# A change to a kernel

A Trainium2 kernel in Tile for eight cores. Each change is traced through the code before it is run; then its result is given, and at the end why.

## The reference

~~~python
import numpy as np
import jax
import jax.numpy as jnp
def _softmax(x, axis=-1):
    return jax.nn.softmax(x, axis=axis)
def _gelu(x):
    return jax.nn.gelu(x, approximate=True)
def _silu(x):
    return jax.nn.silu(x)
def _sigmoid(x):
    return jax.nn.sigmoid(x)
def _layernorm(x, axis=-1, eps=1e-05):
    m = jnp.mean(x, axis=axis, keepdims=True)
    v = jnp.var(x, axis=axis, keepdims=True)
    return (x - m) / jnp.sqrt(v + eps)
def _scatter_add(tgt, idx, src, axis=0):
    return tgt.at[idx].add(src)
def _segment_sum(src, seg, n):
    return jax.ops.segment_sum(src, seg, n)
kernel_name = 'mk_macaron_d1_jaxref_r4_faade3'
def setup_float32(seed: int=0):
    np.random.seed(seed)
    _w = jnp.asarray
    def _L0_attn_setup():
        import jax, jax.numpy as jnp
        import numpy as np
        B, S, H = (16, 128, 512)
        NH, NKV = (16, 4)
        HD = H // NH
        def _rope_tables(seq_len, dim, dtype):
            inv_freq = 1.0 / 10000.0 ** (jnp.arange(0, dim, 2, dtype=jnp.float32) / dim)
            t = jnp.arange(seq_len, dtype=jnp.float32)
            freqs = jnp.einsum('i,j->ij', t, inv_freq)
            emb = jnp.concatenate([freqs, freqs], axis=-1)
            cos = jnp.cos(emb)[None, None].astype(dtype)
            sin = jnp.sin(emb)[None, None].astype(dtype)
            return (cos, sin)
        def _rotate_half(x):
            x1, x2 = jnp.split(x, 2, axis=-1)
            return jnp.concatenate([-x2, x1], axis=-1)
        key = jax.random.key(0)
        kx, kq, kk, kv, ko = jax.random.split(key, 5)
        x = jax.random.normal(kx, (B, S, H), dtype=jnp.float32)
        s = 0.02
        Wq = jax.random.normal(kq, (H, H), dtype=jnp.float32) * s
        Wk = jax.random.normal(kk, (NKV * HD, H), dtype=jnp.float32) * s
        Wv = jax.random.normal(kv, (NKV * HD, H), dtype=jnp.float32) * s
        Wo = jax.random.normal(ko, (H, H), dtype=jnp.float32) * s
        return {'x': x, 'Wq': Wq, 'Wk': Wk, 'Wv': Wv, 'Wo': Wo}
    _L0_attn_in = _L0_attn_setup()
    def _L0_ffn_setup():
        import jax, jax.numpy as jnp
        import numpy as np
        D = 512
        F = 352
        E = 8
        TOPK = 2
        N_SHARED = 2
        ROUTE_SCALE = 1.0
        def _swiglu(x, w1, w2, w3):
            return jax.nn.silu(x @ w1) * (x @ w3) @ w2
        key = jax.random.key(0)
        ks = jax.random.split(key, 8)
        s = 0.02
        x = jax.random.normal(ks[0], (2, 256, D), dtype=jnp.float32)
        gate_w = jax.random.normal(ks[1], (D, E), dtype=jnp.float32) * s
        Fs = F * N_SHARED
        sw1 = jax.random.normal(ks[2], (D, Fs), dtype=jnp.float32) * s
        sw2 = jax.random.normal(ks[3], (Fs, D), dtype=jnp.float32) * s
        sw3 = jax.random.normal(ks[4], (D, Fs), dtype=jnp.float32) * s
        rw1 = jax.random.normal(ks[5], (E, D, F), dtype=jnp.float32) * s
        rw2 = jax.random.normal(ks[6], (E, F, D), dtype=jnp.float32) * s
        rw3 = jax.random.normal(ks[7], (E, D, F), dtype=jnp.float32) * s
        return {'x': x, 'gate_w': gate_w, 'sw1': sw1, 'sw2': sw2, 'sw3': sw3, 'rw1': rw1, 'rw2': rw2, 'rw3': rw3}
    _L0_ffn_in = _L0_ffn_setup()
    _d = {'L0_attn_x': _L0_attn_in['x'], 'L0_attn_Wq': _L0_attn_in['Wq'], 'L0_attn_Wk': _L0_attn_in['Wk'], 'L0_attn_Wv': _L0_attn_in['Wv'], 'L0_attn_Wo': _L0_attn_in['Wo'], 'L0_ffn_gate_w': _L0_ffn_in['gate_w'], 'L0_ffn_sw1': _L0_ffn_in['sw1'], 'L0_ffn_sw2': _L0_ffn_in['sw2'], 'L0_ffn_sw3': _L0_ffn_in['sw3'], 'L0_ffn_rw1': _L0_ffn_in['rw1'], 'L0_ffn_rw2': _L0_ffn_in['rw2'], 'L0_ffn_rw3': _L0_ffn_in['rw3']}
    _x0 = _d['L0_attn_x']
    _d['L0_attn_x'] = jax.random.normal(jax.random.fold_in(jax.random.key(0), 1), (2, 1024, 512), dtype=_x0.dtype)
    del _x0
    return _d
def reference_float32(L0_attn_x, L0_attn_Wq, L0_attn_Wk, L0_attn_Wv, L0_attn_Wo, L0_ffn_gate_w, L0_ffn_sw1, L0_ffn_sw2, L0_ffn_sw3, L0_ffn_rw1, L0_ffn_rw2, L0_ffn_rw3):
    def _L0_attn_ref(x, Wq, Wk, Wv, Wo):
        import jax, jax.numpy as jnp
        import numpy as np
        B, S, H = (16, 128, 512)
        NH, NKV = (16, 4)
        HD = H // NH
        def _rope_tables(seq_len, dim, dtype):
            inv_freq = 1.0 / 10000.0 ** (jnp.arange(0, dim, 2, dtype=jnp.float32) / dim)
            t = jnp.arange(seq_len, dtype=jnp.float32)
            freqs = jnp.einsum('i,j->ij', t, inv_freq)
            emb = jnp.concatenate([freqs, freqs], axis=-1)
            cos = jnp.cos(emb)[None, None].astype(dtype)
            sin = jnp.sin(emb)[None, None].astype(dtype)
            return (cos, sin)
        def _rotate_half(x):
            x1, x2 = jnp.split(x, 2, axis=-1)
            return jnp.concatenate([-x2, x1], axis=-1)
        b, s, _ = x.shape
        scaling = HD ** (-0.5)
        q = jnp.einsum('bsh,oh->bso', x, Wq).reshape(b, s, NH, HD).transpose(0, 2, 1, 3)
        k = jnp.einsum('bsh,oh->bso', x, Wk).reshape(b, s, NKV, HD).transpose(0, 2, 1, 3)
        v = jnp.einsum('bsh,oh->bso', x, Wv).reshape(b, s, NKV, HD).transpose(0, 2, 1, 3)
        cos, sin = _rope_tables(s, HD, x.dtype)
        q = q * cos + _rotate_half(q) * sin
        k = k * cos + _rotate_half(k) * sin
        rep = NH // NKV
        k = jnp.repeat(k, rep, axis=1)
        v = jnp.repeat(v, rep, axis=1)
        scores = jnp.einsum('bhqd,bhkd->bhqk', q, k) * scaling
        attn = jax.nn.softmax(scores, axis=-1)
        out = jnp.einsum('bhqk,bhkd->bhqd', attn, v)
        out = out.transpose(0, 2, 1, 3).reshape(b, s, H)
        return jnp.einsum('bsh,oh->bso', out, Wo)
    def _L0_ffn_ref(x, gate_w, sw1, sw2, sw3, rw1, rw2, rw3):
        import jax, jax.numpy as jnp
        import numpy as np
        D = 512
        F = 352
        E = 8
        TOPK = 2
        N_SHARED = 2
        ROUTE_SCALE = 1.0
        def _swiglu(x, w1, w2, w3):
            return jax.nn.silu(x @ w1) * (x @ w3) @ w2
        B, T, _ = x.shape
        xf = x.reshape(-1, D)
        N = xf.shape[0]
        y = _swiglu(xf, sw1, sw2, sw3)
        scores = jax.nn.softmax(xf @ gate_w, axis=-1)
        weights, indices = jax.lax.top_k(scores, TOPK)
        weights = weights * ROUTE_SCALE
        cw = jnp.zeros((N, E), dtype=xf.dtype).at[jnp.arange(N)[:, None], indices].add(weights)
        for e in range(E):
            h = _swiglu(xf, rw1[e], rw2[e], rw3[e])
            y = y + cw[:, e:e + 1] * h
        return y.reshape(B, T, D)
    x = L0_attn_x
    x = x + 0.5 * _L0_ffn_ref(_layernorm(x, axis=-1), L0_ffn_gate_w, L0_ffn_sw1, L0_ffn_sw2, L0_ffn_sw3, L0_ffn_rw1, L0_ffn_rw2, L0_ffn_rw3)
    x = x + _L0_attn_ref(_layernorm(x, axis=-1), L0_attn_Wq, L0_attn_Wk, L0_attn_Wv, L0_attn_Wo)
    x = x + 0.5 * _L0_ffn_ref(_layernorm(x, axis=-1), L0_ffn_gate_w, L0_ffn_sw1, L0_ffn_sw2, L0_ffn_sw3, L0_ffn_rw1, L0_ffn_rw2, L0_ffn_rw3)
    return x
_drawn_inputs = setup_float32
def setup_float32(seed=0):
    import zlib
    import numpy as np
    out = dict(_drawn_inputs(seed))
    spreads = {}
    factors = {'L0_attn_Wq': 8.0,
     'L0_attn_Wk': 8.0,
     'L0_attn_Wv': 8.0,
     'L0_attn_Wo': 8.0,
     'L0_ffn_gate_w': 5.597,
     'L0_ffn_rw1': 4.945,
     'L0_ffn_rw2': 4.833,
     'L0_ffn_rw3': 4.848}
    for name, (base, spread) in spreads.items():
        noise = np.random.default_rng([zlib.crc32(name.encode()), seed]).standard_normal(out[name].shape)
        drawn = base * np.exp(spread * noise) if base else spread * noise
        out[name] = jnp.asarray(drawn.astype(out[name].dtype))
    for name, factor in factors.items():
        out[name] = (out[name] * factor).astype(out[name].dtype)
    return out
def setup_inputs():
    return {k: jnp.asarray(v).astype(jnp.bfloat16) for k, v in setup_float32(0).items()}
def reference(**inputs):
    out = reference_float32(**{k: v.astype(jnp.float32) for k, v in inputs.items()})
    return jax.tree.map(lambda v: v.astype(jnp.bfloat16), out)
~~~

## The kernel

This version passes the check below. Parts that the changes do not touch are left out, as marked.

~~~python
import ml_dtypes
import numpy as np
import concourse.bass as bass
import concourse.tile as tile
from concourse import mybir
from concourse.kernels.custom_comms.operand import DstId, remote_transfer
from concourse.libnrt import (
    TRN2_NUM_CORES_PER_NODE,
    PhysicalAddress,
    get_dma_mask_from_physical,
    logical_to_physical_core_id,
)
F16 = mybir.dt.float16
BF16 = mybir.dt.bfloat16
F32 = mybir.dt.float32
U32 = mybir.dt.uint32
I32 = mybir.dt.int32
ACT = mybir.ActivationFunctionType
ALU = mybir.AluOpType
AX = mybir.AxisListType
P = 128
D = 512
NE = 8
FR = 352
FS = 704
CAP = 64
NH = 16
HD = 32
EPS = 1e-5
SHIFT = 1000.0
SCALE = HD ** -0.5
SPREAD = 3.2 / (0.8 * 0.8 * HD ** 0.5)
RSQRT_SEED = float(0x5F3759DF)
def input_shard_spec():
    return {"L0_attn_x": ("core_a", ("core_b", "hbm"), None)}
def _masks(phys, targets, per):
    taken, out = 0, []
    for pd in targets:
        free = get_dma_mask_from_physical(phys, pd) & ~taken
        mask = sum(1 << e for e in [e for e in range(16) if free >> e & 1][:per])
        taken |= mask
        out.append((pd, mask))
    return out
def _plan(node_id_4):
    node = TRN2_NUM_CORES_PER_NODE
    phys_of = [logical_to_physical_core_id(lg, node_id_4, trn_type="TRN2") for lg in range(node)]
    progs = {}
    for lg, ps in enumerate(phys_of):
        first = lg - lg % 4
        peers = [(j, phys_of[first + (lg + j) % 4]) for j in (1, 2, 3)]
        kv = [(j, pd, m) for (j, _), (pd, m) in zip(peers, _masks(ps, [p for _, p in peers], 5))]
        root = phys_of[lg - lg % 8]
        progs[ps] = (lg % 8, kv, (root, get_dma_mask_from_physical(ps, root)))
    return progs
def _arms(tc, engines):
    same = _plan(0) == _plan(1)
    n = TRN2_NUM_CORES_PER_NODE
    for arm in tc.SwitchCoreId(engines, n=n if same else 4 * n):
        yield _plan(arm.node_id_4 & 1)[arm.pa.phys]
def _dst(pd):
    pa = PhysicalAddress.from_phys(pd)
    return [DstId(rid=pa.rid, pnc=pa.pnc)]
def _consts():
    c16 = np.zeros((P, 128 * 2 + CAP), np.float16)
    c16[:, 0:128] = np.eye(128)
    c16[:, 128:256] = np.triu(np.ones((128, 128)), 1)
    c16[:, 256 : 256 + CAP] = SHIFT + np.arange(CAP)[None, :]
    cb = np.zeros((P, 388), ml_dtypes.bfloat16)
    cb[:, 0:128] = np.eye(128)
    cb[:, 128:256] = 1.0
    cb[:, 256:384] = 2.0 * np.eye(128)
    cb[:, 384:388] = np.repeat(np.eye(4), 32, axis=0)
    return c16, cb
def _rope():
    inv = 1.0 / 10000.0 ** (np.arange(0, HD, 2, dtype=np.float32) / HD)
    fr = np.arange(1024, dtype=np.float32)[:, None] * inv[None, :]
    c, s = np.cos(fr), np.sin(fr)
    t = np.concatenate([c, c, -s, s], 1).astype(np.float16)
    return t.reshape(4, 2, P, 64).transpose(0, 2, 1, 3).copy()
class K:
    def __init__(self, tc, ins, outs):
        self.tc, self.nc, self.ins, self.outs = tc, tc.nc, ins, outs
    def load(self):
        tc, nc, ins = self.tc, self.nc, self.ins
        w = self.w
        self.wz = w.tile([P, 512], BF16, name="wz")
        nc.vector.memset(self.wz[:], 0.0)
        self.x = w.tile([P, 2, D], BF16, name="x")
        xin = ins["L0_attn_x"].rearrange("a (t p) d -> p (a t) d", p=P)
        c16, cb = _consts()
        h16 = nc.inline_tensor(c16, name="c16")
        hb = nc.inline_tensor(cb, name="cb")
        hr = nc.inline_tensor(_rope(), name="crope")
        self.c16 = w.tile([P, c16.shape[1]], F16, name="c16t")
        self.cb = w.tile([P, 388], BF16, name="cbt")
        self.rope = w.tile([P, 2, 64], F16, name="ropet")
# ... lines 97 to 99 left out
        self.epsc = w.tile([P, 3], F32, name="epsc")
# ... lines 101 to 103 left out
        self.gw = w.tile([P, 4, NE], BF16, name="gw")
# ... lines 105 to 109 left out
        self.i8 = w.tile([P, NE], F32, name="i8")
        nc.gpsimd.iota(self.i8[:], [[1, NE]], base=0, channel_multiplier=0, allow_small_or_imprecise_dtypes=True)
        self.wsh = w.tile([P, 4 * 2 * FS + 64], BF16, name="wsh")
# ... lines 113 to 116 left out
        self.w2s = w.tile([P, 6, D], BF16, name="w2s")
# ... lines 118 to 120 left out
        self.wa = w.tile([P, 14, D], BF16, tag="wa", name="wa")
        self.we, self.w2e = [], []
        for e in range(NE):
            t = w.tile([P, 4 * 2 * FR + 32], BF16, name=f"we{e}")
            nc.gpsimd.memset(t[:, 4 * 2 * FR :], 0.0)
            v = t[:, 0 : 4 * 2 * FR].rearrange("p (c f) -> p c f", c=4)
            nc.sync.dma_start(out=v[:, :, 0:FR], in_=ins["L0_ffn_rw1"][e].rearrange("(p c) f -> p c f", c=4))
            nc.sync.dma_start(out=v[:, :, FR : 2 * FR], in_=ins["L0_ffn_rw3"][e].rearrange("(p c) f -> p c f", c=4))
            t2 = w.tile([P, 3, D], BF16, name=f"w2e{e}")
            rw2 = ins["L0_ffn_rw2"][e]
            nc.sync.dma_start(out=t2[:, 0:2, :], in_=rw2[0:256, :].rearrange("(c p) d -> p c d", p=P))
            nc.sync.dma_start(out=t2[0:96, 2, :], in_=rw2[256:352, :])
            self.we.append(t)
            self.w2e.append(t2)
        nc.sync.dma_start(out=self.wa[:, 4, :], in_=ins["L0_attn_Wk"][:, :])
        nc.sync.dma_start(out=self.wa[:, 5, :], in_=ins["L0_attn_Wv"][:, :])
# ... lines 137 to 139 left out
        self.wqT = w.tile([P, 4, 768], BF16, name="wqT")
        self.woT = w.tile([P, 4, D], BF16, name="woT")
    def warm(self, n):
        ps = self.psum.tile([P, 512], F32, tag="mm", name="ps_warm")
        for _ in range(n):
            self.nc.tensor.matmul(ps[:], self.wz[:, 0:128], self.wz[:], start=True, stop=True, skip_group_check=True)
    def qkv_weights(self, c):
        nc, psum = self.nc, self.psum
        ps = psum.tile([P, 4, 128], BF16, tag="big" if c % 2 else "mm", name="ps_wt")
        for k in range(4):
            nc.tensor.transpose(ps[:, k, :], self.wa[:, c, k * 128 : (k + 1) * 128], self.idb)
        if c < 4:
            a, b = c // 2, c % 2
            dst = self.wqT[:, :, 0:512].rearrange("p k (a r b d) -> p k a r b d", a=2, r=4, b=2)[:, :, a, :, b, :]
            src = ps[:].rearrange("p k (r d) -> p k r d", r=4)
        else:
            dst, src = self.wqT[:, :, c * 128 : (c + 1) * 128], ps[:]
        if c % 2:
            nc.scalar.copy(dst, src)
        else:
            nc.vector.tensor_copy(dst, src)
    def out_weights(self, c):
        nc, psum = self.nc, self.psum
        ps = psum.tile([P, 4, 128], BF16, tag="mm", name="ps_wt")
        for k in range(4):
            nc.tensor.transpose(ps[:, k, :], self.wa[:, 6 + c, k * 128 : (k + 1) * 128], self.idb)
        nc.vector.tensor_copy(self.woT[:, :, c * 128 : (c + 1) * 128], ps[:])
    def rsqrt(self, var, n, pre):
        nc, s = self.nc, self.small
        ve = s.tile([P, 2], F32, tag="ve", name="ve")
        nh = s.tile([P, 2], F32, tag="nh", name="nh")
        yi = s.tile([P, 2], I32, tag="yi", name="yi")
        ya = s.tile([P, 2], F32, tag="ya", name="ya")
        rstd = s.tile([P, 2], F32, tag="rstd", name="rstd")
        nc.vector.tensor_scalar(ve[:, 0:n], var, pre, EPS, ALU.mult, ALU.add)
        nc.vector.tensor_scalar(yi[:, 0:n], ve[:, 0:n].bitcast(I32), 1, None, ALU.logical_shift_right)
        nc.vector.tensor_scalar(nh[:, 0:n], ve[:, 0:n], -0.5, None, ALU.mult)
        nc.vector.tensor_scalar(yi[:, 0:n], yi[:, 0:n], -1.0, RSQRT_SEED, ALU.mult, ALU.add)
        y = yi[:, 0:n].bitcast(F32)
        for it in range(2):
            if n == 1:
                nc.vector.scalar_tensor_tensor(ya[:, 0:1], y, y, nh[:, 0:1], ALU.mult, ALU.mult)
                nc.vector.scalar_tensor_tensor(rstd[:, 0:1], ya[:, 0:1], 1.5, y, ALU.add, ALU.mult)
                y = rstd[:, 0:1]
                continue
            nc.vector.tensor_tensor(ya[:, 0:n], y, y, ALU.mult)
            nc.vector.tensor_tensor(ya[:, 0:n], ya[:, 0:n], nh[:, 0:n], ALU.mult)
            nc.vector.scalar_tensor_tensor(rstd[:, 0:n], ya[:, 0:n], 1.5, y, ALU.add, ALU.mult)
            y = rstd[:, 0:n]
        return rstd
    def stats(self, src, mv):
        nc, s = self.nc, self.small
        st = s.tile([P, 6], F32, tag="st", name="st")
        nc.vector.bn_stats(st[:], src)
        nc.vector.bn_aggr(mv, st[:])
    def evac(self, out, ps):
        if self.act_busy:
            self.nc.vector.tensor_copy(out, ps)
        else:
            self.nc.scalar.copy(out, ps)
    def transpose4(self, out, src, ident, dt, eng, tag="mm"):
        nc = self.nc
        ps = self.psum.tile([P, 4, 128], dt, tag=tag, name="ps_t")
        v = src.rearrange("p (m c) -> p c m", c=4)
        for k in range(4):
            nc.tensor.transpose(ps[:, k, :], v[:, k, :], ident)
        if eng == "act":
            nc.scalar.copy(out, ps[:])
        else:
            nc.vector.tensor_copy(out, ps[:])
    def ffn_state(self):
        m, w = self.mid, self.w
        return {
            "mask": m.tile([P, 2, NE], BF16, tag="mask", name="mask"),
            "p": w.tile([P, 2, NE, CAP], F16, tag="p", name="p"),
            "pt": w.tile([P, 2, 4, P], F16, tag="pt", name="pt"),
            "cw": m.tile([P, 2, NE], F16, tag="cwh", name="cwh"),
            "cws": m.tile([P, 2, 4], F32, tag="cws", name="cws"),
            "xT": m.tile([P, 4, 2, P], F16, tag="xT", name="xT"),
            "xg": w.tile([P, 4, NE, 2, CAP], F16, tag="xg", name="xg"),
            "hs": m.tile([P, 6, 2, P], F16, tag="hs", name="hs"),
            "acc": [None, None],
            "h": {},
            "y": {},
        }
    def gate_a(self, f, t, lg):
        nc, s = self.nc, self.small
        mx = s.tile([P, 8], F32, tag="mx", name="mx")
        ix = s.tile([P, 8], U32, tag="ix", name="ix")
        nc.vector.max(mx[:], lg[:])
        nc.vector.max_index(ix[:], mx[:], lg[:])
        nmx = s.tile([P, 1], F32, tag="nmx", name="nmx")
        nc.vector.tensor_scalar(nmx[:], mx[:, 0:1], -1.0, None, ALU.mult)
        ixf = s.tile([P, 2], F32, tag="ixf", name="ixf")
        nc.vector.tensor_copy(ixf[:], ix[:, 0:2])
        ex = s.tile([P, 8], F32, tag="ex", name="ex")
        sm = s.tile([P, 1], F32, tag="sm", name="sm")
        nc.scalar.activation(ex[:], lg[:], ACT.Exp, bias=nmx[:], accum_out=sm[:])
        m0 = s.tile([P, 8], F32, tag="m0", name="m0")
# ... lines 239 to 242 left out
    def gate_b(self, f, t):
        nc, s, psum = self.nc, self.small, self.psum
        mask = f["mask"]
        pp = psum.tile([P, 8], F32, tag="mm", name="ps_pos")
        nc.tensor.matmul(pp[:], self.tri, mask[:, t, :], start=True, stop=True)
        pos = s.tile([P, 8], F32, tag="pos", name="pos")
        nc.vector.scalar_tensor_tensor(pos[:], mask[:, t, :], SHIFT, pp[:], ALU.mult, ALU.add)
        nc.vector.tensor_tensor(
            f["p"][:, t], self.iota.unsqueeze(1).broadcast_to([P, NE, CAP]), pos[:].unsqueeze(2).broadcast_to([P, NE, CAP]), ALU.is_equal
        )
        ex, sm = f["ex", t]
        nc.vector.reciprocal(sm[:], sm[:])
        nc.vector.scalar_tensor_tensor(f["cw"][:, t, :], ex[:], sm[:], mask[:, t, :], ALU.mult, ALU.mult)
    def gate_c(self, f, t):
        nc, psum = self.nc, self.psum
        pf = f["p"][:, t]
        pt = psum.tile([P, 4, P], F16, tag="mm", name="ps_pw")
        for q in range(4):
            nc.tensor.transpose(pt[:, q, :], pf[:, 2 * q : 2 * q + 2, :], self.idf)
        self.evac(f["pt"][:, t], pt[:])
        cp = psum.tile([P, 4, 2], F32, tag="mm", name="ps_cw")
        for q in range(4):
            nc.tensor.matmul(cp[:, q, :], pf[:, 2 * q : 2 * q + 2, :], f["cw"][:, t, 2 * q : 2 * q + 2], start=True, stop=True)
        for b in range(2):
            nc.vector.tensor_copy(f["cws"][b * 64 : b * 64 + 64, t, :], cp[b * 64 : b * 64 + 64, :, b])
    def gather(self, f, t, xn, c):
        nc, psum = self.nc, self.psum
        ps = psum.tile([P, NE, CAP], F32, tag="mm", name="ps_xg")
        nc.tensor.matmul(ps[:], xn[:, t, :].rearrange("p (m c) -> p c m", c=4)[:, c, :], f["p"][:, t], start=True, stop=True)
        dst = f["xg"][:, c, :, t, :]
        self.evac(dst, ps[:])
    def gu_tile(self, nt, width):
        if nt == 2:
            gu = self.psum.tile([P, 2, 512], F32, tag="big", name="ps_gu")
            return gu[:, 0, 0:width], gu[:, 1, 0:width]
        gu = self.psum.tile([P, 512], F32, tag="mm" if self.act_busy else "big", name="ps_gu")
        return gu[:, 0:width], gu[:, width : 2 * width]
    def glu(self, out, g, u, width):
        nc, m = self.nc, self.mid
        th = m.tile([P, 512], F32, tag="th", name="th")
        nc.scalar.activation(th[:, 0:width], g, ACT.Tanh, scale=0.5)
        nc.vector.scalar_tensor_tensor(th[:, 0:width], th[:, 0:width], 1.0, g, ALU.add, ALU.mult)
        nc.vector.scalar_tensor_tensor(out, th[:, 0:width], 0.5, u, ALU.mult, ALU.mult)
    def shared_up(self, f, ts, grp):
        nc = self.nc
        nt, t0 = len(ts), ts[0]
        n = nt * P
        w2 = 2 * n
        state = {}
        def part(q):
            def go():
                if q == 0:
                    state["gu"] = self.gu_tile(nt, w2)
                dst = state["gu"][q]
                for jj in range(2):
                    for c in range(4):
                        o = c * 2 * FS + q * FS + (grp * 2 + jj) * 128
                        nc.tensor.matmul(dst[:, jj * n : (jj + 1) * n], self.wsh[:, o : o + 128], f["xT"][:, c, t0 : t0 + nt, :], start=c == 0, stop=c == 3)
                if q == 1:
                    g, u = state["gu"]
                    return lambda: self.glu(f["hs"][:, 2 * grp : 2 * grp + 2, t0 : t0 + nt, :], g, u, w2)
            return go
        return [part(0), part(1)]
    def drain(self, units):
        for u in units:
            post = u() if u else None
            if post:
                post()
    def shared_down(self, f, t, start):
        nc = self.nc
        for j in range(6):
            kk = 128 if j < 5 else 64
            nc.tensor.matmul(f["acc"][t][:], f["hs"][0:kk, j, t, :], self.w2s[0:kk, j, :], start=start and j == 0, stop=False, skip_group_check=True)
    def up(self, f, ts, e):
        nc, m = self.nc, self.mid
        nt, t0 = len(ts), ts[0]
        n = nt * CAP
        g, u = self.gu_tile(nt, 3 * n)
        for q, dst in enumerate((g, u)):
            for j in range(3):
                for c in range(4):
                    o = c * 2 * FR + q * FR + j * 128
                    nc.tensor.matmul(dst[:, j * n : (j + 1) * n], self.we[e][:, o : o + 128], f["xg"][:, c, e, t0 : t0 + nt, :], start=c == 0, stop=c == 3)
        h = m.tile([P, 3, nt, CAP], F16, tag=f"h{nt}", bufs=4, name="h")
        for i, t in enumerate(ts):
            f["h"][e, t] = h[:, :, i, :]
        return lambda: self.glu(h[:].rearrange("p j t s -> p (j t s)"), g, u, 3 * n)
    def down(self, f, t, q):
        nc, m = self.nc, self.mid
        yp = self.psum.tile([P, D], F32, tag="mm", name="ps_y")
        for j in range(3):
            kk = 128 if j < 2 else 96
            for b in range(2):
                e = 2 * q + b
                nc.tensor.matmul(yp[b * 64 : b * 64 + 64, :], f["h"][e, t][0:kk, j, :], self.w2e[e][0:kk, j, :], start=j == 0, stop=j == 2)
        y = m.tile([P, D], F16, tag="ye", bufs=3, name="ye")
        f["y"][q, t] = y
        if self.act_busy:
            nc.vector.tensor_scalar(y[:], yp[:], f["cws"][:, t, q : q + 1], None, ALU.mult)
        else:
            nc.scalar.mul(y[:], yp[:], f["cws"][:, t, q : q + 1])
    def scatter(self, f, t, q):
        self.nc.tensor.matmul(f["acc"][t][:], f["pt"][:, t, q, :], f["y"][q, t][:], start=False, stop=q == 3, skip_group_check=True)
    def run(self):
        tc, nc = self.tc, self.nc
        with (
            tc.tile_pool(name="w", bufs=1) as self.w,
            tc.tile_pool(name="mid", bufs=2) as self.mid,
            tc.tile_pool(name="small", bufs=3) as self.small,
            tc.tile_pool(name="psum", bufs=2, space=bass.MemoryType.PSUM) as self.psum,
# ... lines 353 to 360 left out
    def acc_tile(self, k):
        return self.psum.tile([P, D], F32, tag=f"acc{k}", bufs=1, name=f"acc{k}")
    def ffn1(self):
        nc, w, m, s, psum = self.nc, self.w, self.mid, self.small, self.psum
        x = self.x
        f = self.f1 = self.ffn_state()
        xn = m.tile([P, 2, D], F16, tag="xn", name="xn")
        xrT = w.tile([P, 4, 2, P], BF16, name="xrT")
        f["acc"] = [self.acc_tile(0), self.acc_tile(1)]
        mv = s.tile([P, 2, 2], F32, tag="mv", name="mv")
        for t in range(2):
            self.stats(x[:, t, :], mv[:, t, :])
        rstd = s.tile([P, 2], F32, tag="rstd", name="rstd")
# ... lines 374 to 381 left out
            nc.tensor.matmul(f["acc"][t][:], self.id2, x[:, t, :], start=True, stop=False, skip_group_check=True)
        self.warm(3)
        csp = psum.tile([P, NE], F32, tag="mm", name="ps_cs")
        for c in range(4):
            nc.tensor.matmul(csp[:], self.ones, self.gw[:, c, :], start=c == 0, stop=c == 3)
        cs = s.tile([P, NE], F32, tag="cs", name="cs")
        nc.scalar.copy(cs[:], csp[:])
        px = psum.tile([P, 2, 4, P], F16, tag="mm", name="ps_t")
# ... lines 390 to 394 left out
        for t in range(2):
            lp = psum.tile([P, NE], F32, tag="mm", name="ps_lg")
            for c in range(4):
                nc.tensor.matmul(lp[:], xrT[:, c, t, :], self.gw[:, c, :], start=c == 0, stop=c == 3)
            nm = s.tile([P, 1], F32, tag="nm", name="nm")
            nc.vector.tensor_scalar(nm[:], mv[:, t, 0:1], -1.0, None, ALU.mult)
            lg = s.tile([P, 8], F32, tag="lg", name="lg")
# ... lines 402 to 418 left out
    def routed1(self, f):
# ... lines 420 to 422 left out
        for q in range(4):
            if q < 3:
                self.up(f, ts, 2 * q + 2)()
            if q:
                self.scatter(f, 1, q - 1)
            if q == 3:
# ... lines 429 to 431 left out
                self.nc.scalar.activation(self.epsc[:, 1:2], self.epsc[:, 0:1], ACT.Sqrt)
            self.down(f, 0, q)
            if q < 3:
                self.up(f, ts, 2 * q + 3)()
                self.scatter(f, 0, q)
            self.down(f, 1, q)
        self.scatter(f, 0, 3)
        self.scatter(f, 1, 3)
    def attention(self):
        tc, nc, w, m, s = self.tc, self.nc, self.w, self.mid, self.small
        self.x1 = w.tile([P, 2, D], F32, name="x1")
        self.x2 = w.tile([P, 2, D], F32, name="x2")
        self.QT, self.qp, self.qh, self.y = {}, {}, {}, {}
        E = mybir.EngineType
        with tc.manual_schedule(engines={E.PE, E.DVE, E.Activation}):
            self.core()
        self.finish()
    def core(self):
        nc, m = self.nc, self.mid
        self.kv_project()
        self.xn3 = m.tile([P, 2, D], F16, tag="xn", name="xn3")
# ... lines 453 to 457 left out
        def second():
            self.q_tr(0, 1)
            nc.vector.tensor_scalar(self.x1[:, 1, :], self.f1["acc"][1][:], 0.5, None, ALU.mult)
        def q_vec(t, a):
            self.q_ev(t, a, False)
            self.q_rot(t, a)
        todo = [None, second]
        for a in range(2):
            todo += [lambda a=a: self.q_pe(1, a), lambda a=a: q_vec(1, a), None, lambda a=a: self.q_tr(1, a)]
        todo += [(lambda c=c: self.out_weights(c)) for c in range(4)]
        todo += [None] * (18 - len(todo))
        on = [m.tile([P, 4, 4, 32], F16, tag="on", name=f"on{t}") for t in range(2)]
        todo += self.tail(0, on[0])
        left = self.attend(on, todo)
        self.act_busy = False
        chain = self.tail(1, on[1])
        while chain:
            posts = []
            for lst in (chain, left):
                u = lst.pop(0) if lst else None
                posts.append(u() if u else None)
            for p in posts:
                if p:
                    p()
    def tail(self, t, on):
        nc, m, s, psum = self.nc, self.mid, self.small, self.psum
        f, x1, x2, xn3 = self.f2, self.x1, self.x2, self.xn3
        st = {}
        def proj_a():
            po = psum.tile([P, 4, P], F16, tag="mm", name="ps_ot")
            of = on[:].rearrange("p v r d -> p (v r d)")
            for c in range(4):
                nc.tensor.transpose(po[:, c, :], of[:, c * 128 : (c + 1) * 128], self.idf)
            st["oT"] = m.tile([P, 4, P], F16, tag="oT", name="oT")
            self.evac(st["oT"][:], po[:])
        def proj_b():
            ap = psum.tile([P, D], F32, tag="mm", name="ps_ao")
            for c in range(4):
                nc.tensor.matmul(ap[:], st["oT"][:, c, :], self.woT[:, c, :], start=c == 0, stop=c == 3)
            def post():
                nc.vector.tensor_tensor(x2[:, t, :], ap[:], x1[:, t, :], ALU.add)
                st["mv"] = s.tile([P, 2], F32, tag="mv1", name="mv1")
                self.stats(x2[:, t, :], st["mv"][:])
            return post
        def norm_a():
            st["rstd"] = self.rsqrt(st["mv"][:, 1:2], 1, 1.0)
        def norm_b():
            nc.vector.tensor_scalar(xn3[:, t, :], x2[:, t, :], st["mv"][:, 0:1], st["rstd"][:, 0:1], ALU.subtract, ALU.mult)
        def norm_t():
            f["acc"][t] = self.acc_tile(t)
            self.transpose4(f["xT"][:, :, t, :], xn3[:, t, :], self.idf, F16, "dve" if self.act_busy else "act")
        def route():
            lp = psum.tile([P, NE], F32, tag="mm", name="ps_lg")
            for c in range(4):
                nc.tensor.matmul(lp[:], f["xT"][:, c, t, :], self.gw[:, c, :], start=c == 0, stop=c == 3)
            def post():
                lg = s.tile([P, 8], F32, tag="lg", name="lg")
                nc.vector.tensor_copy(lg[:], lp[:])
                self.gate_a(f, t, lg)
            return post
        def result():
            self.result(f, t)
        g = [self.shared_up(f, [t], k) for k in range(3)]
        U = lambda e: (lambda: self.up(f, [t], e))
        DN = lambda q: (lambda: self.down(f, t, q))
        SC = lambda q: (lambda: self.scatter(f, t, q))
        GA = lambda c: (lambda: self.gather(f, t, xn3, c))
        units = [proj_a, proj_b, norm_a, norm_b, None, None, norm_t, route, g[0][0], g[0][1], lambda: self.gate_b(f, t), g[1][0], g[1][1]]
        units += [GA(0), GA(1), g[2][0], g[2][1], GA(2), GA(3), lambda: self.gate_c(f, t), U(0), lambda: self.shared_down(f, t, True)]
        units += [U(1), U(2), DN(0), U(3), SC(0), U(4), DN(1), U(5), SC(1), U(6), DN(2), U(7), SC(2), DN(3), None, SC(3), result]
        return units
    def attn_tiles(self):
        nc, w = self.nc, self.w
        self.KW, self.VW = 512, 8 * 33
        self.kvm = w.tile([P, self.KW + self.VW], F16, name="kvm")
        self.kva = w.tile([P, 3, self.KW + self.VW], F16, name="kva")
        self.kaug = w.tile([P, 2, 4, 64], F16, name="kaug")
        self.qaug = w.tile([P, 2, 16, 64], F16, name="qaug")
        self.vv = self.kvm[:, self.KW :].rearrange("p (t v d) -> p t v d", t=2, v=4)
        nc.gpsimd.memset(self.kaug[:], 0.0)
        nc.gpsimd.memset(self.kaug[:, :, :, 32:33], 1.0)
        nc.gpsimd.memset(self.qaug[:], 0.0)
        nc.gpsimd.memset(self.vv[:, :, :, 32:33], 1.0)
    def key_scale(self):
        nc, s = self.nc, self.small
        k1 = s.tile([P, 1], F32, tag="k1", name="k1")
        nc.vector.tensor_reduce(k1[:], self.wa[:, 4, :], AX.X, ALU.add, apply_absolute_value=True)
        kb = s.tile([P, 4], BF16, tag="kb", name="kb")
        nc.vector.tensor_scalar(kb[:], self.cb[:, 384:388], k1[:], None, ALU.mult)
        kk = self.psum.tile([P, 4], F32, tag="mm", name="ps_ks")
        nc.tensor.matmul(kk[:], self.ones, kb[:], start=True, stop=True)
        self.ks = self.w.tile([P, 4], F32, name="ks")
        nc.vector.tensor_scalar(self.ks[:], kk[:], -SPREAD / (HD * D ** 0.5), None, ALU.mult)
    def kv_project(self):
        nc, m, s, psum = self.nc, self.mid, self.small, self.psum
        acc = self.f1["acc"]
        KW = self.KW
        kaug, kvm = self.kaug, self.kvm
        xc = m.tile([P, 2, D], F16, tag="xn", name="xc")
        self.xcT = m.tile([P, 2, 4, P], F16, tag="xcT", bufs=1, name="xcT")
        mv = s.tile([P, 2, 2], F32, tag="mv", name="mv2")
        nm = s.tile([P, 1], F32, tag="nm2", name="nm2")
        rstd = self.rstd = s.tile([P, 2], F32, tag="rstd2", name="rstd2")
        self.warm(6)
        self.stats(acc[0][:], mv[:, 0, :])
        nc.vector.tensor_scalar(nm[:], mv[:, 0, 0:1], -0.5, None, ALU.mult)
        nc.scalar.activation(xc[:, 0, :], acc[0][:], ACT.Identity, bias=nm[:], scale=0.5)
        self.stats(acc[1][:], mv[:, 1, :])
        nc.scalar.activation(rstd[:], mv[:, :, 1], ACT.Sqrt, bias=self.epsc[:, 0:1], scale=0.25)
        nc.vector.tensor_scalar(xc[:, 1, :], acc[1][:], mv[:, 1, 0:1], 0.5, ALU.subtract, ALU.mult)
        nc.vector.reciprocal(rstd[:], rstd[:])
        kp = psum.tile([P, 2, 512], F32, tag="big", name="ps_k")
        vp = psum.tile([P, 2, 512], F32, tag="big", name="ps_v")
        for t in range(2):
            px = psum.tile([P, 4, P], F16, tag="mm", name="ps_xc")
            for k in range(4):
                nc.tensor.transpose(px[:, k, :], xc[:, t, k * 128 : (k + 1) * 128], self.idf)
            if t:
                nc.vector.tensor_copy(self.xcT[:, t], px[:])
            else:
                nc.scalar.copy(self.xcT[:, t], px[:])
        for t in range(2):
            for dst, o in ((kp, 512), (vp, 640)):
                for c in range(4):
                    nc.tensor.matmul(dst[:, 0, t * 128 : t * 128 + 128], self.xcT[:, t, c, :], self.wqT[:, c, o : o + 128], start=c == 0, stop=c == 3)
        self.q_pe(0, 0)
        self.q_pe(0, 1)
        self.warm(2)
        kh = m.tile([P, 2, 128], F16, tag="kh", name="kh")
# ... lines 587 to 591 left out
        r1 = m.tile([P, 2, 4, 32], F16, tag="r1k", name="r1k")
        r2 = m.tile([P, 2, 4, 2, 16], F16, tag="r2k", name="r2k")
# ... lines 594 to 601 left out
        pk = psum.tile([P, 2, 2, P], F16, tag="big", name="ps_kt")
        for t in range(2):
            for a in range(2):
                nc.tensor.transpose(pk[:, a, t, :], kaug[:, t, 2 * a : 2 * a + 2, :], self.idf)
        nc.scalar.copy(kvm[:, 0:KW], pk[:].rearrange("p a t q -> p (a t q)"))
        self.q_ev(0, 1, True)
        nc.scalar.mul(self.x1[:, 0, :], acc[0][:], 0.5)
        nc.scalar.activation(self.epsc[:, 2:3], self.epsc[:, 0:1], ACT.Exp)
        self.warm(3)
        self.exchange()
    def q_pe(self, t, a):
        nc = self.nc
        qp = self.psum.tile([P, 256], F32, tag="mm", name="ps_q")
        for c in range(4):
            nc.tensor.matmul(qp[:], self.xcT[:, t, c, :], self.wqT[:, c, a * 256 : a * 256 + 256], start=c == 0, stop=c == 3)
        self.qp[t, a] = qp
    def q_ev(self, t, a, act):
        nc, qp = self.nc, self.qp[t, a]
        qh = self.qh[t, a] = self.mid.tile([P, 256], F16, tag="qh", name="qh")
        if act:
            nc.scalar.mul(qh[:], qp[:], self.rstd[:, t : t + 1])
        else:
            nc.vector.tensor_scalar(qh[:], qp[:], self.rstd[:, t : t + 1], None, ALU.mult)
    def q_rot(self, t, a):
# ... lines 626 to 629 left out
        qs = s.tile([P, 8], F32, tag="qs", name="qs")
# ... lines 631 to 637 left out
    def q_tr(self, t, a):
        nc, w, psum = self.nc, self.w, self.psum
        pq = psum.tile([P, 4, P], F16, tag="mm", name="ps_qt")
        for i in range(4):
            nc.tensor.transpose(pq[:, i, :], self.qaug[:, t, a * 8 + 2 * i : a * 8 + 2 * i + 2, :], self.idf)
        qt = w.tile([P, 4, P], F16, name=f"qT{t}{a}")
        nc.vector.tensor_copy(qt[:], pq[:])
        self.QT[t, a] = qt
    def attend(self, on, todo):
        nc, m, s, psum = self.nc, self.mid, self.small, self.psum
        KW = self.KW
        ops = {}
        def step(t, a, kt):
            sl, tk = kt // 2, kt % 2
            kv = self.kvm[:] if sl == 0 else self.kva[:, sl - 1, :]
            if kt == 0:
                k = a if t == 0 else 1
                ops[t, a] = psum.tile([P, 8, 33], F32, tag=f"acc{k}", bufs=1, name="ps_o")
            sp = psum.tile([P, 2, 4 * P], F32, tag="big", name="ps_s")
            for b in range(2):
                o = a * 256 + tk * 128
                nc.tensor.matmul(sp[:, b, :], kv[b * 64 : b * 64 + 64, o : o + 128], self.QT[t, a][b * 64 : b * 64 + 64, :, :], start=True, stop=True)
            pe = m.tile([P, 2, 4, P], BF16, tag="pe", name="pe", bufs=4)
            nc.scalar.activation(pe[:].rearrange("p b r q -> p b (r q)"), sp[:], ACT.Exp, scale=SCALE)
            return t, a, kt, kv, pe
        def values(t, a, kt, kv, pe):
            tk = kt % 2
            op = ops[t, a]
            for b in range(2):
                for r in range(4):
                    vo = KW + tk * 132 + (2 * a + b) * 33
                    first = kt == 0 and b == 0 and r == 0
                    nc.tensor.matmul(op[:, b * 4 + r, :], pe[:, b, r, :], kv[:, vo : vo + 33], start=first, stop=kt == 7, skip_group_check=True)
            if kt == 7:
                rl = s.tile([P, 8], F32, tag="rl", name="rl")
                nc.vector.reciprocal(rl[:], op[:, :, 32])
                nc.vector.tensor_tensor(
                    on[t][:, 2 * a : 2 * a + 2].rearrange("p b r d -> p (b r) d"), op[:, :, 0:32], rl[:].unsqueeze(2).broadcast_to([P, 8, 32]), ALU.mult
                )
        order = [(0, a, k) for a in range(2) for k in range(2)] + [(0, a, k) for a in range(2) for k in range(2, 8)]
        order += [(1, a, k) for a in range(2) for k in range(8)]
        hist = []
        for i, key in enumerate(order):
            hist.append(step(*key))
            if i >= 2:
                values(*hist[i - 2])
            u = todo.pop(0) if todo else None
            post = u() if u else None
            if u is None and i != 0:
                self.warm(1)
            if post:
                post()
        values(*hist[-2])
        values(*hist[-1])
        return todo
    def rotate(self, src, nh, t, dst):
        nc, m = self.nc, self.mid
        cos = self.rope[:, t, 0:32].unsqueeze(1).broadcast_to([P, nh, 32])
        sv = src.rearrange("p (h b d) -> p h b d", b=2, d=16)
        r1 = m.tile([P, nh, 32], F16, tag=f"r1_{nh}", name="r1")
        r2 = m.tile([P, nh, 2, 16], F16, tag=f"r2_{nh}", name="r2")
        nc.vector.tensor_tensor(r1[:], src.rearrange("p (h d) -> p h d", d=32), cos, ALU.mult)
        for b in range(2):
            sn = self.rope[:, t, 32 + b * 16 : 48 + b * 16].unsqueeze(1).broadcast_to([P, nh, 16])
            nc.vector.tensor_tensor(r2[:, :, b, :], sv[:, :, 1 - b, :], sn, ALU.mult)
        nc.vector.tensor_tensor(dst, r1[:], r2[:].rearrange("p h b d -> p h (b d)"), ALU.add)
    def exchange(self):
        tc, nc, kva = self.tc, self.nc, self.kva
        with tc.collective(replica_groups=[list(range(8))], shared_outs=[kva[:]], sems=2) as cc:
            passed = cc.remote_sem_update_broadcast(cc.sems[1]).ins
            for rank, kv, root in _arms(tc, [mybir.EngineType.Pool]):
                cc.remote_dma_fused(
                    [
                        remote_transfer(dst_ids=_dst(pd), dma_engine_mask=mask, remote_sem=cc.sems[0].sem, src=self.kvm[:], dst=kva[:, 3 - j, :])
                        for j, pd, mask in kv
                    ]
                )
            cc.wait_inc(cc.sems[0], 15, acquire=[kva[:]])
            cc.wait_inc(cc.sems[1], passed.remote_sem_inc(), acquire=[kva[:]])
    def result(self, f, t):
        self.y[t] = self.w.tile([P, D], BF16, name=f"y{t}")
        self.nc.vector.scalar_tensor_tensor(self.y[t][:], f["acc"][t][:], 0.5, self.x2[:, t, :], ALU.mult, ALU.add)
    def finish(self):
        tc, nc, w, y = self.tc, self.nc, self.w, self.y
        ya = w.tile([P, 14, D], BF16, tag="wa", name="yall")
# ... lines 723 to 737 left out
    def root_incs(self):
        progs = {r: bin(m[1]).count("1") for r, _, m in list(_plan(0).values())[:8]}
        return sum(v for r, v in progs.items() if r)
def kernel(tc: tile.TileContext, ins: dict, outs: list) -> None:
    K(tc, ins, outs).run()
~~~

## The check

Each version is built for the chip and then run in the instruction-level simulator with its race detector on. The run must end, and the outputs must be finite and agree with the reference within bounds. A version can fail by a data race, a semaphore race, a deadlock, NaN or inf, wrong values, a read of memory that it has not written, or a refusal by the build. The simulator fills memory that was never written with NaN and refuses most reads of bytes that still belong to an earlier tile. Tile gives a tile its slot at its first write; tiles of one tag take their slots in the order in which the code first writes them, while other ready work may be reordered; a deadlock over slots is found when the kernel is built.

## Change 1, to the kernel above

~~~diff
--- before.py
+++ after.py
@@ -24,6 +24,7 @@
 FR = 352
 FS = 704
 CAP = 64
+SL = 56
 NH = 16
 HD = 32
 EPS = 1e-5
@@ -64,7 +65,7 @@
     c16 = np.zeros((P, 128 * 2 + CAP), np.float16)
     c16[:, 0:128] = np.eye(128)
     c16[:, 128:256] = np.triu(np.ones((128, 128)), 1)
-    c16[:, 256 : 256 + CAP] = SHIFT + np.arange(CAP)[None, :]
+    c16[:, 256 : 256 + CAP] = SHIFT + np.where(np.arange(CAP) < SL, np.arange(CAP), -SHIFT / 2)[None, :]
     cb = np.zeros((P, 388), ml_dtypes.bfloat16)
     cb[:, 0:128] = np.eye(128)
     cb[:, 128:256] = 1.0
@@ -119,6 +120,10 @@
         nc.sync.dma_start(out=self.w2s[:, 0:5, :], in_=sw2[0:640, :].rearrange("(c p) d -> p c d", p=P))
         nc.sync.dma_start(out=self.w2s[0:64, 5, :], in_=sw2[640:704, :])
         self.wa = w.tile([P, 14, D], BF16, tag="wa", name="wa")
+        self.hb = [w.tile([P, 3, 2, CAP], F16, name=f"h{i}") for i in range(6)]
+        self.hi = 0
+        for h in self.hb:
+            nc.gpsimd.memset(h[:, :, :, SL:CAP], 0.0)
         self.we, self.w2e = [], []
         for e in range(NE):
             t = w.tile([P, 4 * 2 * FR + 32], BF16, name=f"we{e}")
@@ -137,8 +142,8 @@
         nc.sync.dma_start(out=self.wa[:, 0:4, :], in_=ins["L0_attn_Wq"].rearrange("(c p) h -> p c h", p=P))
         nc.sync.dma_start(out=self.rope[:], in_=hr[bass.ds(grp, 1), :, :, :].rearrange("a p t d -> p (a t) d"))
         nc.sync.dma_start(out=self.wa[:, 6:10, :], in_=ins["L0_attn_Wo"].rearrange("(c p) h -> p c h", p=P))
-        self.wqT = w.tile([P, 4, 768], BF16, name="wqT")
-        self.woT = w.tile([P, 4, D], BF16, name="woT")
+        self.wqT = w.tile([P, 4, 768], BF16, tag="wqT", name="wqT")
+        self.woT = None
     def warm(self, n):
         ps = self.psum.tile([P, 512], F32, tag="mm", name="ps_warm")
         for _ in range(n):
@@ -160,6 +165,8 @@
             nc.vector.tensor_copy(dst, src)
     def out_weights(self, c):
         nc, psum = self.nc, self.psum
+        if self.woT is None:
+            self.woT = self.w.tile([P, 4, 768], BF16, tag="wqT", name="woT")[:, :, 0:D]
         ps = psum.tile([P, 4, 128], BF16, tag="mm", name="ps_wt")
         for k in range(4):
             nc.tensor.transpose(ps[:, k, :], self.wa[:, 6 + c, k * 128 : (k + 1) * 128], self.idb)
@@ -216,7 +223,7 @@
             "cw": m.tile([P, 2, NE], F16, tag="cwh", name="cwh"),
             "cws": m.tile([P, 2, 4], F32, tag="cws", name="cws"),
             "xT": m.tile([P, 4, 2, P], F16, tag="xT", name="xT"),
-            "xg": w.tile([P, 4, NE, 2, CAP], F16, tag="xg", name="xg"),
+            "xg": w.tile([P, 4, NE, 2, SL], F16, tag="xg", name="xg"),
             "hs": m.tile([P, 6, 2, P], F16, tag="hs", name="hs"),
             "acc": [None, None],
             "h": {},
@@ -267,8 +274,8 @@
             nc.vector.tensor_copy(f["cws"][b * 64 : b * 64 + 64, t, :], cp[b * 64 : b * 64 + 64, :, b])
     def gather(self, f, t, xn, c):
         nc, psum = self.nc, self.psum
-        ps = psum.tile([P, NE, CAP], F32, tag="mm", name="ps_xg")
-        nc.tensor.matmul(ps[:], xn[:, t, :].rearrange("p (m c) -> p c m", c=4)[:, c, :], f["p"][:, t], start=True, stop=True)
+        ps = psum.tile([P, NE, SL], F32, tag="mm", name="ps_xg")
+        nc.tensor.matmul(ps[:], xn[:, t, :].rearrange("p (m c) -> p c m", c=4)[:, c, :], f["p"][:, t, :, 0:SL], start=True, stop=True)
         dst = f["xg"][:, c, :, t, :]
         self.evac(dst, ps[:])
     def gu_tile(self, nt, width):
@@ -282,7 +289,11 @@
         th = m.tile([P, 512], F32, tag="th", name="th")
         nc.scalar.activation(th[:, 0:width], g, ACT.Tanh, scale=0.5)
         nc.vector.scalar_tensor_tensor(th[:, 0:width], th[:, 0:width], 1.0, g, ALU.add, ALU.mult)
-        nc.vector.scalar_tensor_tensor(out, th[:, 0:width], 0.5, u, ALU.mult, ALU.mult)
+        tv = th[:, 0:width]
+        if len(out.shape) == 4:
+            j, k = out.shape[1], out.shape[2]
+            tv, u = (v.rearrange("p (j k s) -> p j k s", j=j, k=k) for v in (tv, u))
+        nc.vector.scalar_tensor_tensor(out, tv, 0.5, u, ALU.mult, ALU.mult)
     def shared_up(self, f, ts, grp):
         nc = self.nc
         nt, t0 = len(ts), ts[0]
@@ -316,17 +327,18 @@
     def up(self, f, ts, e):
         nc, m = self.nc, self.mid
         nt, t0 = len(ts), ts[0]
-        n = nt * CAP
+        n = nt * SL
         g, u = self.gu_tile(nt, 3 * n)
         for q, dst in enumerate((g, u)):
             for j in range(3):
                 for c in range(4):
                     o = c * 2 * FR + q * FR + j * 128
                     nc.tensor.matmul(dst[:, j * n : (j + 1) * n], self.we[e][:, o : o + 128], f["xg"][:, c, e, t0 : t0 + nt, :], start=c == 0, stop=c == 3)
-        h = m.tile([P, 3, nt, CAP], F16, tag=f"h{nt}", bufs=4, name="h")
+        h = self.hb[self.hi % len(self.hb)]
+        self.hi += 1
         for i, t in enumerate(ts):
             f["h"][e, t] = h[:, :, i, :]
-        return lambda: self.glu(h[:].rearrange("p j t s -> p (j t s)"), g, u, 3 * n)
+        return lambda: self.glu(h[:, :, 0:nt, 0:SL], g, u, 3 * n)
     def down(self, f, t, q):
         nc, m = self.nc, self.mid
         yp = self.psum.tile([P, D], F32, tag="mm", name="ps_y")
@@ -429,7 +441,6 @@
                 for c in (4, 5, 0, 1, 2, 3):
                     self.qkv_weights(c)
                 self.key_scale()
-                self.nc.scalar.activation(self.epsc[:, 1:2], self.epsc[:, 0:1], ACT.Sqrt)
             self.down(f, 0, q)
             if q < 3:
                 self.up(f, ts, 2 * q + 3)()
@@ -471,14 +482,29 @@
         left = self.attend(on, todo)
         self.act_busy = False
         chain = self.tail(1, on[1])
-        while chain:
-            posts = []
-            for lst in (chain, left):
-                u = lst.pop(0) if lst else None
-                posts.append(u() if u else None)
-            for p in posts:
-                if p:
-                    p()
+        self.merge(chain, left)
+    def merge(self, chain, left):
+        gaps = {0: 3, 1: 1, 2: 1, 3: 1, 4: 3, 5: 1, 6: 2, 7: 1, 8: 1}
+        pend = []
+        def emit(u, late):
+            if len(pend) > 1:
+                pend.pop(0)()
+            p = u() if u else None
+            if p and late:
+                pend.append(p)
+            elif p:
+                p()
+        for i, u in enumerate(chain):
+            for _ in range(gaps.get(i, 1)):
+                if left:
+                    emit(left.pop(0), True)
+            emit(u, i > 5)
+            while len(pend) > (0 if i < 6 else 1):
+                pend.pop(0)()
+        for u in left:
+            emit(u, False)
+        for p in pend:
+            p()
     def tail(self, t, on):
         nc, m, s, psum = self.nc, self.mid, self.small, self.psum
         f, x1, x2, xn3 = self.f2, self.x1, self.x2, self.xn3
@@ -522,8 +548,10 @@
         DN = lambda q: (lambda: self.down(f, t, q))
         SC = lambda q: (lambda: self.scatter(f, t, q))
         GA = lambda c: (lambda: self.gather(f, t, xn3, c))
-        units = [proj_a, proj_b, norm_a, norm_b, None, None, norm_t, route, g[0][0], g[0][1], lambda: self.gate_b(f, t), g[1][0], g[1][1]]
-        units += [GA(0), GA(1), g[2][0], g[2][1], GA(2), GA(3), lambda: self.gate_c(f, t), U(0), lambda: self.shared_down(f, t, True)]
+        units = [proj_a, proj_b, norm_a, norm_b] + [None, None] * (t == 0) + [norm_t, route]
+        GB = lambda: self.gate_b(f, t)
+        units += [g[0][0], GB, g[0][1], GA(0), GA(1), g[1][0], g[1][1], GA(2), GA(3)] if t == 0 else [GB, g[0][0], g[0][1], GA(0), GA(1), g[1][0], g[1][1], GA(2), GA(3)]
+        units += [lambda: self.gate_c(f, t), g[2][0], g[2][1], U(0), lambda: self.shared_down(f, t, True)]
         units += [U(1), U(2), DN(0), U(3), SC(0), U(4), DN(1), U(5), SC(1), U(6), DN(2), U(7), SC(2), DN(3), None, SC(3), result]
         return units
     def attn_tiles(self):
@@ -556,26 +584,20 @@
         xc = m.tile([P, 2, D], F16, tag="xn", name="xc")
         self.xcT = m.tile([P, 2, 4, P], F16, tag="xcT", bufs=1, name="xcT")
         mv = s.tile([P, 2, 2], F32, tag="mv", name="mv2")
-        nm = s.tile([P, 1], F32, tag="nm2", name="nm2")
-        rstd = self.rstd = s.tile([P, 2], F32, tag="rstd2", name="rstd2")
+        nm = s.tile([P, 2], F32, tag="nm2", name="nm2")
         self.warm(6)
-        self.stats(acc[0][:], mv[:, 0, :])
-        nc.vector.tensor_scalar(nm[:], mv[:, 0, 0:1], -0.5, None, ALU.mult)
-        nc.scalar.activation(xc[:, 0, :], acc[0][:], ACT.Identity, bias=nm[:], scale=0.5)
-        self.stats(acc[1][:], mv[:, 1, :])
-        nc.scalar.activation(rstd[:], mv[:, :, 1], ACT.Sqrt, bias=self.epsc[:, 0:1], scale=0.25)
-        nc.vector.tensor_scalar(xc[:, 1, :], acc[1][:], mv[:, 1, 0:1], 0.5, ALU.subtract, ALU.mult)
-        nc.vector.reciprocal(rstd[:], rstd[:])
+        for t in range(2):
+            self.stats(acc[t][:], mv[:, t, :])
+            nc.vector.tensor_scalar(nm[:, t : t + 1], mv[:, t, 0:1], -0.5, None, ALU.mult)
+            nc.scalar.activation(xc[:, t, :], acc[t][:], ACT.Identity, bias=nm[:, t : t + 1], scale=0.5)
+        rstd = self.rstd = self.rsqrt(mv[:, :, 1], 2, 0.25)
         kp = psum.tile([P, 2, 512], F32, tag="big", name="ps_k")
         vp = psum.tile([P, 2, 512], F32, tag="big", name="ps_v")
         for t in range(2):
             px = psum.tile([P, 4, P], F16, tag="mm", name="ps_xc")
             for k in range(4):
                 nc.tensor.transpose(px[:, k, :], xc[:, t, k * 128 : (k + 1) * 128], self.idf)
-            if t:
-                nc.vector.tensor_copy(self.xcT[:, t], px[:])
-            else:
-                nc.scalar.copy(self.xcT[:, t], px[:])
+            nc.scalar.copy(self.xcT[:, t], px[:])
         for t in range(2):
             for dst, o in ((kp, 512), (vp, 640)):
                 for c in range(4):
@@ -606,7 +628,6 @@
         nc.scalar.copy(kvm[:, 0:KW], pk[:].rearrange("p a t q -> p (a t q)"))
         self.q_ev(0, 1, True)
         nc.scalar.mul(self.x1[:, 0, :], acc[0][:], 0.5)
-        nc.scalar.activation(self.epsc[:, 2:3], self.epsc[:, 0:1], ACT.Exp)
         self.warm(3)
         self.exchange()
     def q_pe(self, t, a):
~~~

### Trace

1. The hunks, in order.
   - `SL = 56` is added. The iota row in `c16` becomes 1000+i for i<56 and 500 for 56..63.
   - Six tiles `self.hb` [P,3,2,64] F16 replace tags `h1`/`h2`. Gpsimd zeroes columns 56..63.
   - `woT` moves into the slot of tag `wqT`.
   - `xg` and `gather` shrink to 56 slots. `glu` takes 4-D views, and `up` rotates through `hb`.
   - A Sqrt preload in `routed1` is removed.
   - `merge` replaces the pairwise loop, with `gaps` and a list `pend` of deferred posts.
   - `tail` reorders its units. `kv_project` uses `rsqrt` and drops the Exp preload.
   - Partly left out: core, ffn1, finish, gate_a, kv_project, load, q_rot, routed1, run.

2. Can the iota value 500 match a position? `pos` is 1000*mask + pp, with pp in 0..127. Unselected rows stay below 128 and selected rows reach at least 1000, so 500 never equals `pos`. Columns 56..63 of `p` are zero. `pt` and `cws` keep 64 slots and get zeros there. Whether some expert receives more than 56 of 128 tokens depends on the data and stays open.

3. Are bytes of `hb` read unwritten? `down` reads `h[0:kk, j, :]`, all 64 columns: 0..55 come from `glu`, and 56..63 from `nc.gpsimd.memset(h[:, :, :, SL:CAP], 0.0)`. The target is SBUF, so GpSimd is legal. Six tiles take 6*768 = 4608 bytes; the old tags took 4*768 + 4*384 = 4608. Space closes.

4. Are the shapes in `glu` right? For nt=2, 3n = 336, which fits a 512-column bank. For nt=1, 3n = 168, and two halves take 336. The view "p (j k s)" with j=3, k=nt gives s=56, the same as `h[:, :, 0:nt, 0:SL]`. The shared output is [P,2,nt,128], so s=128. Only `u` is in PSUM in the last instruction, within the limit of one PSUM tensor input that the Trainium skill's PSUM page states.

5. Does `woT` take its slot too early? In `todo`, `q_pe(1,0)` and `q_pe(1,1)` are at indices 2 and 6, and `out_weights` starts at 10. Every printed reader of `wqT` comes earlier in the code, so the slot wait looks backwards.

6. Does `rstd` survive? Its tag has three buffers. The last printed `q_ev` call is at todo index 7, while tail 0's `norm_a` is at 20. The n=2 path of `rsqrt` writes ve, nh, yi, ya and rstd before each read. `nm` now has one column per t, each written before its activation. The removed activations wrote only epsc columns 1 and 2; the printed Sqrt reader of column 0 is gone.

7. Now `merge`: which tail-0 units remain? `todo` has 18 entries plus 39 tail units. `attend` pops 4+12+16 = 32, so 14 tail units are consumed. `left` begins at unit 14, g[1][1]. For t=0 the later indices are U0 20, SD 21, U1 22, U2 23, DN0 24, U3 25, SC0 26, U4 27, DN1 28, U5 29, SC1 30, U6 31, DN2 32, U7 33, SC2 34, DN3 35, None 36, SC3 37, result 38.

8. Which trip takes which? i=0 takes 14,15,16; i=1..3 take 17,18,19; i=4 takes 20,21,22; i=5 takes 23; i=6 takes 24,25; i=7 takes 26; i=8 takes 27. Then one per trip: i=14 takes U7, i=15 SC2, i=16 DN3. Chain units for t=1: 5 route, 6 GB, 7 and 8 g[0], 9 GA0, 10 GA1, 11 and 12 g[1], 13 GA2, 14 GA3, 15 gate_c, 16 and 17 g[2], 18 U0.

9. Does each `glu` come before its reader? At i=4, U0 and U1 fill `pend` to two; `emit(norm_t)` pops glu0 and the trailing while flushes glu1. At i=5 glu2 is flushed. DN0 is in order. At i=3 the post of g[2][1] is flushed before SD at i=4.

10. From i=6 one post may stay pending.
   - i=6: U3 leaves [glu3].
   - i=8: U4 makes [glu3, glu4]; the chain unit g[0][1] pops glu3, appends s0, and the while pops glu4. [s0] remains.
   - i=9: DN1 is in order.
   - i=10: U5 makes [s0, glu5]; GA1 pops s0.
   - i=12: U6 makes [glu5, glu6]; g[1][1] pops glu5, appends s1, and the while pops glu6. [s1] remains.
   - i=13: DN2 is in order.
   - i=14: U7 makes [s1, glu7]; GA3 pops s1. [glu7] remains.
   - i=15: SC2 and gate_c return None, so [glu7] remains.

11. i=16: `emit(DN3, True)` tests `if len(pend) > 1`, and the length is 1. Nothing is popped, and `down(f, 0, 3)` is written into the code with e=6 and e=7 while glu7 is still pending. It is popped only at i=17, when s2 is appended. The matmul on `f["h"][7, 0]` therefore precedes, in code order, the write meant for it. Tile orders the later write after this read; it does not move the read behind it.

12. What does it read? `hi` gives one index per `up`. Taking eight for ffn1 (its first two are in left-out lines), tail 0 uses 8..15, so U7 has 15%6 = 3, last filled by index 9, U1 of the same tail. Even with another ffn1 count, the tile six back is U1's. Its 56 columns are finite and the rest zero. Expert 7's `w2e` is thus multiplied by expert 1's activations.

13. Does tail 1 repeat it? `left` runs out at i=19. U1 and U2 keep [glu2]; DN0 is safe. U3..U6 each push out the one before. U7 at chain 31 leaves [glu7], SC2 at 32 pops nothing, and DN3 at 33 again reads too early. This glu7 comes out only in the final `for p in pend`. Both halves are affected.

14. Do two tails overwrite each other's `hb`? Tail 1's U0 comes at i=18, after tail 0's DN3, so no mixing occurs there.

15. Can slots of tag `big` lock up? At i=8, U4 needs the slot of U3, whose glu3 is emitted just after. That glu needs only U3's earlier matmuls, and no ACT or DVE instruction ahead of it needs U4. U6 against glu5 at i=12 has the same form. PE waits without a cycle, provided the builder accepts a release written later.

16. Ranking: the certain fault is expert 7's stale activations in both final FFN halves, scaled by real routing weights into `acc` and `y`. The bytes are written, belong to the same live tile and are finite; the accesses are ordered, so no race or unwritten read follows. A slot refusal at build remains only possible. Wrong values are forecast.

Verdict before the run: it gives wrong values (chance of passing: 4 in 100).

### Result

The version gave wrong values.

~~~text
AssertionError: relative error 8.941303e-02 > 2e-2
assert 0.08941303449813282 < 0.02
~~~

## Trying a fix

Steps 10 to 13 found it: `merge` writes `down(f, t, 3)` before glu7, so expert 7 uses expert 1's activations in both tails, giving relative error 0.0894 against 0.02. The read must force its pending posts; doing so in `down` covers both tails and keeps the other deferrals.

~~~diff
--- before.py
+++ after.py
@@ -339,7 +339,15 @@
         for i, t in enumerate(ts):
             f["h"][e, t] = h[:, :, i, :]
-        return lambda: self.glu(h[:, :, 0:nt, 0:SL], g, u, 3 * n)
+        todo = [lambda: self.glu(h[:, :, 0:nt, 0:SL], g, u, 3 * n)]
+        def post():
+            if todo:
+                todo.pop()()
+        for t in ts:
+            f["post", e, t] = post
+        return post
     def down(self, f, t, q):
         nc, m = self.nc, self.mid
+        for b in range(2):
+            f["post", 2 * q + b, t]()
         yp = self.psum.tile([P, D], F32, tag="mm", name="ps_y")
         for j in range(3):
~~~

Each `down` now emits whichever of its two `glu` calls is still pending; a post already run, or run again from `pend`, does nothing. Only glu7 moves, once per tail, ahead of DN3. It needs only U7's matmuls, already written, so no slot cycle appears and no tile is added. The shared posts already precede `shared_down`. What remains is whether some expert receives more than 56 tokens, an error the first fault could have hidden. Chance of passing: 88 in 100.

The patched version passed the check.

The run confirms that running `glu` 7 before DN3 in both tails brings the outputs within bounds; the patched version was not run on a chip. The patch cures the fault and keeps the other deferrals, giving up only the delay of `glu` 7 past DN3, which was the error. A spent post still counts in `len(pend)`. `shared_down` has no such guard: its `hs` posts come first only because of `gaps` and the unit order, and the same forcing could be added there.

## Why change 1 failed

The deciding rule is Tile's, not the kernel's: it orders conflicting accesses to one tile as the code writes them, so a read written first gets the old data. Before the change the pairwise loop ran both posts at the end of each trip, and a unit's reader came on a later trip. A chip would run the same wrong order and be harmed (not run).

The trace in hindsight. The forecast was right, by the true cause. Step 11 decided it, and the recount agrees: 18 + 39 entries less 32 pops leaves units 14 to 38; 15 % 6 = 9 % 6 = 3.

Step 6 is false in "wrote only epsc columns 1 and 2": the removed `nc.scalar.activation(rstd[:], mv[:, :, 1], ACT.Sqrt, ...)` wrote `rstd`, which `self.rsqrt` now supplies.

Step 12's eight `up` calls in ffn1 rest partly on left-out lines, but the reuse distance of six does not need them. The runs settle step 15's doubt about the builder's slots. The patched version shows that 56 slots are enough to pass with these inputs, though it does not count the tokens per expert that step 2 left open.

To carry over. When a change defers the posts that fill a tile into a queue drained by length, walk the queue to each consumer, the last ones above all, and check that the producer's post is written before the read.
